# A change to a kernel

A Trainium2 kernel in raw Bass for eight cores. Each change is traced through the code before it is run; then its result is given, and at the end why.

## The inputs

From the reference program:

~~~python
kernel_name = 'mk_prb_d1_jaxref_2048_7d9f79'
def setup_inputs(seed: int = 0):
    np.random.seed(seed)
    _w = jnp.asarray
    def _L0_attn_setup():
        import jax, jax.numpy as jnp
        import numpy as np
        C = 8.0
        B, S, D = (4, 4096, 2048)
        key = jax.random.key(seed)
        k1, k2, k3, k4 = jax.random.split(key, 4)
        x = jax.random.normal(k1, (B, S, D), dtype=jnp.float32)
        std = 1.0 / np.sqrt(D)
        Wa = jax.random.normal(k2, (D, D), dtype=jnp.float32) * std
        Wx = jax.random.normal(k3, (D, D), dtype=jnp.float32) * std
        ba = jnp.zeros((D,), dtype=jnp.float32)
        bx = jnp.zeros((D,), dtype=jnp.float32)
        u = jax.random.uniform(k4, (D,), minval=0.9, maxval=0.999, dtype=jnp.float32)
        Lam = -jnp.log(u ** (-1.0 / C) - 1.0)
        return {'x': x, 'Wa': Wa, 'Wx': Wx, 'ba': ba, 'bx': bx, 'Lam': Lam}
    _L0_attn_in = _L0_attn_setup()
    def _L0_ffn_setup():
        import jax, jax.numpy as jnp
        import numpy as np
        RANK = 64
        SCALING = 1.0 / RANK
        TEMPERATURE = 1.0
        key = jax.random.key(seed)
        k_x, k_a, k_b, k_w = jax.random.split(key, 4)
        B_, S, D = (4, 2048, 2048)
        E, R, O = (8, RANK, 2048)
        x = jax.random.normal(k_x, (B_, S, D), dtype=jnp.float32)
        A = jax.random.normal(k_a, (E, R, D), dtype=jnp.float32) * (1.0 / np.sqrt(D))
        Bw = jax.random.normal(k_b, (E, O, R), dtype=jnp.float32) * 0.02
        Wr = jax.random.normal(k_w, (E, D), dtype=jnp.float32) * (1.0 / np.sqrt(D))
        br = jnp.zeros((E,), dtype=jnp.float32)
        return {'x': x, 'A': A, 'B': Bw, 'Wr': Wr, 'br': br}
    _L0_ffn_in = _L0_ffn_setup()
    _d = {
        "L0_attn_x": _L0_attn_in["x"],
        "L0_attn_Wa": _L0_attn_in["Wa"],
        "L0_attn_Wx": _L0_attn_in["Wx"],
        "L0_attn_ba": _L0_attn_in["ba"],
        "L0_attn_bx": _L0_attn_in["bx"],
        "L0_attn_Lam": _L0_attn_in["Lam"],
        "L0_ffn_A": _L0_ffn_in["A"],
        "L0_ffn_B": _L0_ffn_in["B"],
        "L0_ffn_Wr": _L0_ffn_in["Wr"],
        "L0_ffn_br": _L0_ffn_in["br"],
    }
    _x0 = _d["L0_attn_x"]
    _d["L0_attn_x"] = jax.random.normal(jax.random.fold_in(jax.random.key(seed), 1), (8, 2048, 2048), dtype=_x0.dtype)
    del _x0
    return _d
~~~

## The kernel

This version passes the check below. Parts that the changes do not touch are left out, as marked.

~~~python
import numpy as np
from contextlib import ExitStack
import concourse.bass as bass
import concourse.mybir as mybir
from concourse.bass_utils import run_bass_kernel_spmd
F32 = mybir.dt.float32
BF16 = mybir.dt.bfloat16
F16 = mybir.dt.float16
AF = mybir.ActivationFunctionType
ALU = mybir.AluOpType
AX = mybir.AxisListType.X
S = 2048
D = 2048
ER = 512
EPS = 1e-5
XS = 128.0
NC = 2
NR = 5
LA = 4
# ... lines 20 to 27 left out
class Queue:
    def __init__(self, sem):
        self.sem = sem
        self.items = []
        self.met = {}
    def need(self, toks):
        for t in toks:
            if t is None:
                continue
            if isinstance(t, list):
                self.need(t)
                continue
            sem, v = t
            if self.met.get(id(sem), 0) < v:
                self.met[id(sem)] = v
                self.items.append(("wait", sem.h, v))
    def op(self, name, *args, after=(), inc=True, **kw):
        self.need(after)
        if inc:
            tok = self.sem.bump(1)
            self.items.append(("op", name, args, kw, self.sem.h, 1))
            return tok
        self.items.append(("op", name, args, kw, None, 0))
        return None
    def dma(self, out, in_, sem, after=()):
        self.need(after)
        tok = sem.bump(16)
        self.items.append(("dma", out, in_, sem.h))
        return tok
# ... lines 57 to 61 left out
            "stt": lambda: e.scalar_tensor_tensor,
            "scan": lambda: e.tensor_tensor_scan,
            "copy": lambda: e.tensor_copy, "memset": lambda: e.memset,
# ... lines 65 to 79 left out
def build_nc():
    nc = bass.Bass("TRN2", target_bir_lowering=False)
    def din(name, shape, dt=F32):
        return nc.dram_tensor(name, shape, dt, kind="ExternalInput").ap()
    xin = din("x", [S, D])
    xT = din("xT", [D, S])
    wu = din("wu", [16, 4, 128, 1024])
    apk = din("apk", [D, ER])
    btu = din("btu", [16, 128, 512])
    wr_d = din("wr", [128, 128])
    ba_d = din("ba_t", [128, 16])
    bx_d = din("bx_t", [128, 16])
    lam_d = din("lam_t", [128, 16])
    brb_d = din("brb", [128, 32])
    id_d = din("ident", [128, 128])
# ... lines 95 to 100 stand in the diff
        return Sem(top.enter_context(nc.semaphore(name)))
    def sb(name, shape, dt=F32):
        return top.enter_context(nc.sbuf_tensor(name, shape, dt))
    ident = sb("identf", [128, 128])
    ones = sb("onesf", [128, 128])
    selr = sb("selrf", [128, 8])
    brb = sb("brbf", [128, 32])
    ba = sb("ba_s", [128, 16])
    bx = sb("bx_s", [128, 16])
    lam = sb("lam_s", [128, 16])
    cng = sb("cng", [128, 16])
    epsb = sb("epsb", [128, 1])
    wrhl = sb("wrhl", [128, 512], BF16)
# ... lines 114 to 121 stand in the diff
    g_pr = sb("g_pr", [128, 32])
    g_pm = sb("g_pm", [128, 32])
    g_c1 = sb("g_c1", [128, 32])
    g_c2 = sb("g_c2", [128, 32])
    g_g = sb("g_g", [128, 32])
    g_mx = sb("g_mx", [128, 4])
    g_sm = sb("g_sm", [128, 4])
    g_rc = sb("g_rc", [128, 4])
    g_tm = sb("g_tm", [128, 4])
    xh = [sb(f"xh{j}", [128, 4096], F16) for j in range(7)]
    xl = [sb(f"xl{j}", [128, 4096], F16) for j in range(7)]
# ... lines 133 to 139 stand in the diff
    PE = Queue(newsem("q_pe"))
    ACT = Queue(newsem("q_act"))
    DVE = Queue(newsem("q_dve"))
    POOL = Queue(newsem("q_pool"))
    SP = Queue(newsem("q_sp"))
    def xc(j, kt, lo=False):
        t = xl[j] if lo else xh[j]
        return t[:, kt * 512:kt * 512 + 512]
    def ks(kt):
        return slice(kt * 128, kt * 128 + 128)
    def tcols(c, tb):
        return slice(c * 1024 + tb * 512, c * 1024 + tb * 512 + 512)
    def half(t, j):
        return t[:, j * 512:j * 512 + 512]
    s_cst = newsem("s_cst")
# ... lines 155 to 160 stand in the diff
    s_stg = [newsem(f"s_stg{j}") for j in range(2)]
    x_ok = [[None] * 8 for _ in range(7)]
    x_free = [None] * 7
    row_free = [[None] * 8 for _ in range(7)]
# ... lines 165 to 171 stand in the diff
    for t, d in ((ident, id_d), (ones, on_d), (selr, sel_d), (brb, brb_d),
                 (ba, ba_d), (bx, bx_d), (lam, lam_d)):
        cst = ACT.dma(t[:], d, s_cst)
    wrf = ch[17]
    wr_ld = ACT.dma(wrf[:, 0:128], wr_d, s_ch[17])
    eps_ok = DVE.op("memset", epsb[:], EPS)
    e1 = ACT.op("activation", cng[:], lam[:], AF.Exp, scale=-1.0, after=[cst])
# ... lines 179 to 181 left out
    def wr_view(o):
        return bass.AP(wrhl, o, [[512, 128], [32, 16], [1, 8]])
    wr_src = bass.AP(wrf, 0, [[512, 128], [8, 16], [1, 8]])
    wr1 = ACT.op("activation", wr_view(0), wr_src, AF.Copy, after=[wr_ld, z])
    wr_ok = DVE.op("tensor_tensor", wr_view(8), wr_src, wr_view(0),
                   ALU.subtract, after=[wr_ld, wr1])
# ... lines 188 to 197 stand in the diff
            w.append(st_hist.get("aggr"))
        t = DVE.op("bn_stats", st6[:, 6 * j:6 * j + 6], buf, after=w)
        if j == 3:
            st_hist["aggr"] = DVE.op("bn_aggr", mv[c][:, 2 * i:2 * i + 2],
# ... lines 202 to 346 stand in the diff
        elif kt < 8:
            mh, ml, xt_ok = tmp_view(kt, False), tmp_view(kt, True), tmp_ok[kt]
        else:
            mh, ml, xt_ok = xc(6, kt - 8), xc(6, kt - 8, True), x_ok[6][kt - 8]
        h_mov.append((kt, mh, ml))
        for e in range(4):
            for i, (w, m) in enumerate(((hi, mh), (hi, ml), (lo, mh))):
                p = PE.op("matmul", bank[HB[e]][:], w[:, ks(e)], m,
                          start=(n == 0 and i == 0), stop=(n == 15 and i == 2),
                          skip_group_check=True,
                          after=[a_ok[n], xt_ok,
                                 bank_free[HB[e]] if n == 0 else None],
                          inc=(i == 2 and (e == 3 or n == 15)))
# ... lines 360 to 365 stand in the diff
                    k, m0, m1 = h_mov[n - 3 + g]
                    r = PE.op("matmul", bank[RB][32 * g:32 * g + 32, :],
                              wrhl[:, k * 32:k * 32 + 32], m1 if i else m0,
                              start=(n == 3 and i == 0),
                              stop=(n == 15 and i == 1),
                              skip_group_check=True, tile_position=(0, 32 * g),
                              after=[wr1, wr_ok,
                                     bank_free[RB] if n == 3 else None],
                              inc=(i == 1 and g == 3))
# ... lines 375 to 388 left out
        bank_free[RB] = [lg]
# ... lines 390 to 405 left out
        bank_free[gb] = [t]
# ... lines 407 to 437 left out
    def gated(c, tb, e, buf, free, h_ok, p, gb):
        i = e % 2
        hf = buf["H"][e]
        t = DVE.op("tensor_tensor", hf, hf, bank[gb][:], ALU.mult,
                   after=[h_ok[e], p])
        bank_free[gb] = [t]
# ... lines 444 to 450 stand in the diff
                    after=[h, q])
        free["SG"][i] = [s]
        hg_ok[c, e, tb] = s
        return [h, q, s]
    UNITS = 16
    ITEMS = [(0, "P1"), (0, "P2")]
    for u in range(UNITS):
# ... lines 458 to 463 left out
        ITEMS += [(u, "H2")] if y else []
        if u + 1 < UNITS:
            ITEMS.append((u + 1, "P1"))
        ITEMS += [(u, "H3")] if y else []
        ITEMS += [(u, "P3"), (u, "P4")]
        if u + 1 < UNITS:
            ITEMS.append((u + 1, "P2"))
# ... lines 471 to 477 stand in the diff
    def gate_phase(c, background):
        slot_n[0] = 0
        roles = {0: {"A11": 4, "A12": 5, "A21": 0, "A22": 1, "S1": 2, "S2": 3}}
        for u in range(UNITS):
            p = roles[u]
            roles[u + 1] = {"A11": p["S1"], "A12": p["A11"], "A21": p["A21"],
                            "A22": p["S2"], "S1": p["A12"], "S2": p["A22"]}
        ld, made, idle, split_tok, slot, prod, post = {}, {}, {}, {}, {}, {}, {}
        hg_ld = {}
        def load(u, name, free):
            blk = ("A11", "A12", "A21", "A22").index(name)
            r = roles[u][name]
            ld[u, name] = SP.dma(wf[r][:], wu[u, blk], s_wf[r],
                                 after=[free, wf_free[r]])
            wf_free[r] = []
        def combine(q):
            if q >= NP:
                return
            u, name = ITEMS[q]
            r = roles[u]
            if name == "P6":
                t = DVE.op("tensor_tensor", wf[r["S1"]][:], wf[r["A21"]][:],
                           wf[r["A22"]][:], ALU.add,
                           after=[ld[u, "A21"], ld[u, "A22"],
                                  idle.get((u, "S1")), wf_free[r["S1"]]])
                made[u, "S1"] = t
                made[u, "S2"] = DVE.op("tensor_tensor", wf[r["S2"]][:],
                                       wf[r["S1"]][:], wf[r["A11"]][:],
                                       ALU.subtract,
                                       after=[t, ld[u, "A11"],
                                              idle.get((u, "S2")),
                                              wf_free[r["S2"]]])
                wf_free[r["S1"]] = wf_free[r["S2"]] = []
            if name == "P7":
                made[u, "S3"] = DVE.op("tensor_tensor", wf[r["A21"]][:],
                                       wf[r["A11"]][:], wf[r["A21"]][:],
                                       ALU.subtract, after=[made[u, "S1"]])
            if name == "P3":
                made[u, "S4"] = DVE.op("tensor_tensor", wf[r["A12"]][:],
                                       wf[r["A12"]][:], wf[r["S2"]][:],
                                       ALU.subtract,
                                       after=[made[u, "S2"], split_tok[u, "P2"]])
        def prep(q):
# ... lines 521 to 533 left out
            src, ok = {"P1": ("A11", "A11"), "P2": ("A12", "A12"),
                       "P6": ("S2", "S2"), "P5": ("S1", "S1"),
                       "P7": ("A21", "S3"), "P3": ("A12", "S4"),
                       "P4": ("A22", "A22")}[name]
            tok = ld[u, ok] if ok[0] == "A" else made[u, ok]
# ... lines 539 to 545 stand in the diff
            if n >= UNITS:
                if name == "P4":
                    for x in range(6):
                        wf_free[x] = [h, p, made[u, "S4"]] + split_tok[u, "P3"]
                return
            if name == "P5":
# ... lines 552 to 560 left out
        def product(q):
            u, name = ITEMS[q]
            s = slot[q]
            hi, lo = ring[s][:, 0:1024], ring[s][:, 1024:2048]
            if name[0] == "H":
                kb = int(name[1])
                for o in range(2):
# ... lines 568 to 570 left out
                    for tb in range(2):
                        b = YBK[2 * o + tb]
                        mh, ml = half(hi, tb), half(lo, tb)
                        for i, (wt, m) in enumerate(((bh, mh), (bh, ml), (bl, mh))):
                            p = PE.op("matmul", bank[b][:], wt, m,
                                      start=(kb == 0 and i == 0),
                                      stop=(kb == 3 and i == 2),
                                      skip_group_check=True,
# ... lines 579 to 673 left out
        def finish(hp, blk):
# ... lines 675 to 680 left out
            outs.append((hp, blk, o))
        def stores():
            for hp, blk, o in outs:
                ht = hp + 8 * (blk // 2)
                r = RTB[blk]
                ch_free[r] = [SP.dma(out[ks(ht), tcols(c, blk % 2)], ch[r][:],
# ... lines 687 to 703 stand in the diff
            hp, isx = u // 2, u % 2
            h1, h2 = hp, hp + 8
            if name == "P1":
                copy_out(u, "P1", S1B)
            elif name == "P6":
                copy_out(u, "P6", S2B)
            elif name == "P7":
                copy_out(u, "P7", S1B)
            if not isx:
                if name == "P2":
                    t = add_out(u, "P2", S1B, AB[0])
                    a_t[0] = sig(AB[0], ch[AB[0]][:], ba, h1, t)
                    if hp > 0:
                        scan(hp - 1, 2)
# ... lines 718 to 740 stand in the diff
                    a_t[2] = t
                    for blk, ht in ((0, h1), (3, h2), (1, h1), (2, h2)):
                        a_t[blk] = ACT.op("activation", ch[AB[blk]][:],
# ... lines 744 to 749 stand in the diff
                for blk in range(4):
                    s_t[blk] = ACT.op("activation", ch[SB[blk]][:],
                                      ch[AB[blk]][:], AF.Square,
                                      after=[a_t[blk], ch_free[SB[blk]]])
                    ch_free[SB[blk]] = []
                i_t[0] = i_add
            elif name == "P6":
                for blk in range(4):
# ... lines 758 to 761 left out
                    s_t[blk] = ACT.op("activation", ch[SB[blk]][:],
                                      ch[SB[blk]][:], AF.Sqrt, scale=-1.0,
                                      bias=1.0, after=[s_t[blk]])
# ... lines 765 to 799 left out
        done = [0]
        def step(q):
            combine(q + LA + 1)
            product(q)
            prep(q + LA)
            after_product(q)
            background(q)
            done[0] = q + 1
# ... lines 808 to 1033 stand in the diff
    for b in range(4):
# ... lines 1035 to 1040 stand in the diff
            SP.run(sync)
        @blk.tensor
        def _(tensor):
            PE.run(tensor)
        @blk.scalar
        def _(scalar):
            ACT.run(scalar)
        @blk.vector
        def _(vector):
            DVE.run(vector)
        @blk.gpsimd
        def _(gpsimd):
# ... lines 1053 to 1055 left out
def _prep_shared(inputs):
# ... lines 1057 to 1059 left out
    A = np.asarray(inputs["L0_ffn_A"], f32)
# ... lines 1061 to 1100 left out
~~~

## The check

Each version is built for the chip and then run in the instruction-level simulator with its race detector on. The run must end, and the outputs must be finite and agree with the reference within bounds. A version can fail by a data race, a semaphore race, a deadlock, NaN or inf, wrong values, a read of memory that it has not written, or a refusal by the build. The simulator fills memory that was never written with NaN and refuses most reads of bytes that still belong to an earlier tile. The race detector takes semaphore waits and drains, with what follows from them, as order. Queue order serves between TensorE's matmuls and transposes, except in the row-tile case below; on another engine it does not order a compute instruction's write after an earlier compute instruction's read, whatever the distance. It also counts as data races, when nothing orders them, two engines on one PSUM bank and 32-partition quadrant, reads included; two matmuls from different row tiles of one tiling mode into one bank and quadrant; and two Pool instructions in which different Q7 cores both read or both write the same 16 partitions, the cores being counted from each operand's start partition. A wait on an engine's compute instruction covers its earlier compute instructions. Most reads of SBUF or PSUM bytes last written under another tensor's name are refused, padding included.

## Change 1, to the kernel above

~~~diff
--- before.py
+++ after.py
@@ -95,6 +95,8 @@
     on_d = din("ones", [128, 128])
     sel_d = din("selr", [128, 8])
     out = nc.dram_tensor("out", [D, S], F32, kind="ExternalOutput").ap()
+    ad = nc.dram_tensor("ad", [16, 128, 1024], BF16, kind="Internal").ap()
+    xnd = nc.dram_tensor("xnd", [D, 1024], F32, kind="Internal").ap()
     hgd = nc.dram_tensor("hgd", [2, 4, 128, 2048], BF16, kind="Internal").ap()
     top = ExitStack()
     def newsem(name):
@@ -114,8 +116,10 @@
     car = sb("car", [128, 16])
     st6 = sb("st6", [128, 24])
     mv = [sb(f"mv{c}", [128, 16]) for c in range(NC)]
-    sd = sb("sd", [128, 4])
-    rs = sb("rs", [128, 4])
+    sd = sb("sd", [128, 8])
+    rs = sb("rs", [128, 8])
+    rsx = sb("rsx", [128, 8])
+    nbx = sb("nbx", [128, 8])
     g_lt = sb("g_lt", [128, 32])
     g_ls = sb("g_ls", [128, 32])
     g_ex = sb("g_ex", [128, 32])
@@ -133,7 +137,7 @@
     ring = [sb(f"ring{j}", [128, 2048], BF16) for j in range(NR)]
     btb = sb("btb", [128, 2048], BF16)
     wf = [sb(f"wf{j}", [128, 1024]) for j in range(6)]
-    ch = [sb(f"ch{j}", [128, 512]) for j in range(18)]
+    ch = [sb(f"ch{j}", [128, 512]) for j in range(19)]
     aux = [sb(f"aux{j}", [128, 512]) for j in range(2)]
     bank = [top.enter_context(nc.psum_tensor(f"pb{j}", [128, 512], F32))
             for j in range(8)]
@@ -155,6 +159,9 @@
     s_wf = [newsem(f"s_wf{j}") for j in range(6)]
     s_wh = [newsem(f"s_wh{j}") for j in range(12)]
     s_ch = [newsem(f"s_ch{j}") for j in range(18)]
+    s_ar = [newsem(f"s_ar{j}") for j in range(16)]
+    s_ad = [newsem(f"s_ad{j}") for j in range(16)]
+    s_nd = [newsem(f"s_nd{j}") for j in range(2)]
     s_out = [newsem(f"s_out{j}") for j in range(4)]
     s_rg = [newsem(f"s_rg{j}") for j in range(NR)]
     s_aux = [newsem(f"s_aux{j}") for j in range(2)]
@@ -165,7 +172,7 @@
     hg_ok = {}
     wf_free = [[] for _ in range(6)]
     ring_free = [[] for _ in range(NR)]
-    ch_free = [[] for _ in range(18)]
+    ch_free = [[] for _ in range(19)]
     aux_free = [[], []]
     bank_free = [[] for _ in range(8)]
     btb_free = []
@@ -188,10 +195,6 @@
     ch_free[17] = [wr_ok]
     sq0 = ACT.op("activation", sd[:, 0:1], epsb[:], AF.Sqrt, after=[eps_ok])
     st_hist = {}
-    def stat_load(c, i, j, buf, sem, free):
-        row = c * 1024 + i * 128
-        return SP.dma(buf, xin[row:row + 128, j * 512:j * 512 + 512], sem,
-                      after=[free])
     def stat_sum(c, i, j, buf, ld):
         w = [ld]
         if j == 0:
@@ -202,145 +205,186 @@
                                      st6[:], after=[t])
             st_hist[(c, i)] = st_hist["aggr"]
         return t
-    BM, BR = 0, 2
-    def bcast_tile(c, tb, i, dgm, dgr, free):
-        k = 8 * tb + 2 * i
-        t = ACT.op("activation", sd[:, i:i + 1], mv[c][:, k + 1:k + 2], AF.Sqrt,
-                   bias=epsb[:], after=[st_hist[(c, 4 * tb + i)], sq0,
-                                        st_hist.get("dg")])
-        m = DVE.op("tensor_scalar", dgm[:, ks(i)], ident[:], mv[c][:, k:k + 1],
-                   None, ALU.mult, after=[cst, free, st_hist[(c, 4 * tb + i)]])
-        r = DVE.op("reciprocal", rs[:, i:i + 1], sd[:, i:i + 1], after=[t])
-        r = DVE.op("tensor_scalar", dgr[:, ks(i)], ident[:], rs[:, i:i + 1], XS,
-                   ALU.mult, ALU.mult, after=[r])
-        if i == 3:
-            st_hist["dg"] = r
-        PE.op("matmul", bank[BM][:, ks(i)], ones[:], dgm[:, ks(i)], start=True,
-              stop=True, skip_group_check=True, after=[cst, m, bank_free[BM]],
-              inc=False)
-        return PE.op("matmul", bank[BR][:, ks(i)], ones[:], dgr[:, ks(i)],
-                     start=True, stop=True, skip_group_check=True,
-                     after=[r, bank_free[BR]])
-    def bcast_end(p):
-        m = DVE.op("copy", aux[0][:], bank[BM][:], after=[p, aux_free[0]])
-        r = ACT.op("activation", aux[1][:], bank[BR][:], AF.Copy,
-                   after=[p, aux_free[1]])
-        bank_free[BM], bank_free[BR] = [m], [r]
+    BCM, BCR = ch[7], ch[18]
+    def bcast_diag(c, tb, free):
+        w = [st_hist[(c, 4 * tb + 3)], st_hist.get("dg"), cst, free]
+        var = bass.AP(mv[c], 8 * tb + 1, [[16, 128], [2, 4]])
+        t = ACT.op("activation", sd[:, 0:4], var, AF.Sqrt, bias=epsb[:], after=w)
+        r = DVE.op("reciprocal", rs[:, 0:4], sd[:, 0:4], after=[t])
+        for i in range(4):
+            k = 8 * tb + 2 * i
+            DVE.op("tensor_scalar", BCM[:, ks(i)], ident[:], mv[c][:, k:k + 1],
+                   None, ALU.mult, after=w)
+            r = DVE.op("tensor_scalar", BCR[:, ks(i)], ident[:], rs[:, i:i + 1],
+                       XS, ALU.mult, ALU.mult, after=[r])
+        st_hist["dg"] = r
+        return r
+    def bcast(dg):
+        for b, d in ((4, BCM), (5, BCR)):
+            for i in range(4):
+                p = PE.op("matmul", bank[b][:, ks(i)], ones[:], d[:, ks(i)],
+                          start=True, stop=True, skip_group_check=True,
+                          after=[cst, dg, bank_free[b]], inc=(i == 3))
+        m = DVE.op("copy", BCM[:], bank[4][:], after=[p])
+        r = ACT.op("activation", BCR[:], bank[5][:], AF.Copy, after=[p])
+        bank_free[4], bank_free[5] = [m], [r]
         return [m, r]
     wh = [half(wf[j // 2], j % 2) for j in range(12)]
-    CX = (13, 14, 15, 16, 17)
-    XB = {j: wh[j] for j in range(8)}
-    XB.update({12 + j: ch[b][:] for j, b in enumerate(CX)})
-    xb_sem = {j: s_wh[j] for j in range(8)}
-    xb_sem.update({12 + j: s_ch[b] for j, b in enumerate(CX)})
-    POOLS = [list(range(8)), list(range(8)) + [12, 13, 14, 15, 16],
-             [12, 13, 14, 15, 16, 4, 5, 6, 7]]
-    xb_free = {j: [] for j in XB}
-    xb_idle = list(XB)
-    def xb_next(pool):
-        b = next(j for j in xb_idle if j in POOLS[pool])
-        xb_idle.remove(b)
+    XB = wh[:8]
+    xb_free = {j: [] for j in range(8)}
+    xb_idle = list(range(8))
+    def xb_next():
+        b = xb_idle.pop(0)
         return b, XB[b]
     def xb_give(b, toks):
         xb_free[b] = list(toks)
         xb_idle.append(b)
-    def split(src, ready, j, kt, extra=()):
-        w = [ready, x_free[j], row_free[j][kt], list(extra)]
+    def split(src, ready, j, kt):
+        w = [ready, x_free[j], row_free[j][kt]]
         t = ACT.op("activation", xc(j, kt), src, AF.Copy, after=w)
-        p = POOL.op("tensor_tensor", xc(j, kt, True), src, xc(j, kt),
-                    ALU.subtract, after=w + [t])
+        p = DVE.op("tensor_tensor", xc(j, kt, True), src, xc(j, kt),
+                   ALU.subtract, after=w + [t])
         x_ok[j][kt] = [t, p]
         return [t, p]
-    def x_load(pool, c, tb, kt):
-        b, v = xb_next(pool)
-        ld = SP.dma(v, xT[ks(kt), tcols(c, tb)], xb_sem[b], after=[xb_free[b]])
-        return b, v, ld
-    def x_norm(v, ld, bc):
-        t = DVE.op("tensor_tensor", v, v, aux[0][:], ALU.subtract, after=[ld, bc])
-        return DVE.op("tensor_tensor", v, v, aux[1][:], ALU.mult, after=[t])
-    x1_ld = {}
-    def x_first_load(c, n):
-        x1_ld[n] = x_load(0, c, 0, KORD[n])
-    def x_first(c, n, bc):
-        kt = KORD[n]
-        b, v, ld = x1_ld[n]
-        t = x_norm(v, ld, bc)
-        xb_give(b, split(v, t, 0 if kt < 8 else 4, kt % 8))
-        aux_free[0] = aux_free[1] = [t]
     TMP = (3, 4, 5, 6, 7, 8, 9, 10)
     tmp_ok = [None] * 8
     chx = [t[:].bitcast(F16) for t in ch]
     def tmp_view(kt, lo):
         return half(chx[TMP[kt]], 1 if lo else 0)
-    held = {}
-    x2_ld = {}
-    def x_second_load(c, kt):
-        pool = 1 if kt < 6 else 2
-        x2_ld[kt] = (x_load(pool, c, 1, kt), x_load(pool, c, 1, kt + 8))
-    def x_second(c, kt, bc):
-        pool = 1 if kt < 6 else 2
-        (b1, B12, l1), (b2, B22, l2) = x2_ld[kt]
-        n1 = x_norm(B12, l1, bc)
-        n2 = x_norm(B22, l2, bc)
-        aux_free[0] = aux_free[1] = [n2]
+    def combos(kt, B12, n1, B22, n2):
         w = [n1, ch_free[TMP[kt]]]
         t = ACT.op("activation", tmp_view(kt, False), B12, AF.Copy, after=w)
-        p12 = POOL.op("tensor_tensor", tmp_view(kt, True), B12,
-                      tmp_view(kt, False), ALU.subtract, after=w + [t])
-        tmp_ok[kt] = [t, p12]
+        d12 = DVE.op("tensor_tensor", tmp_view(kt, True), B12,
+                     tmp_view(kt, False), ALU.subtract, after=w + [t])
+        tmp_ok[kt] = [t, d12]
         s22 = split(B22, n2, 6, kt)
-        b3, T1 = xb_next(pool)
+        b3, T1 = xb_next()
         q = DVE.op("tensor_tensor", T1, B12, xc(0, kt), ALU.subtract,
                    after=[n1, xb_free[b3], x_ok[0][kt]])
         q = DVE.op("tensor_tensor", T1, T1, xc(0, kt, True), ALU.subtract, after=[q])
-        sT1 = split(T1, q, 5, kt)
-        b4, T3 = xb_next(pool)
+        b4, T3 = xb_next()
         q3 = DVE.op("tensor_tensor", T3, B22, B12, ALU.subtract,
                     after=[n1, n2, xb_free[b4]])
-        xb_give(b1, [t, p12, q3])
-        b5, T2 = xb_next(pool)
+        sT1 = split(T1, q, 5, kt)
+        b5, T2 = xb_next()
         q2 = DVE.op("tensor_tensor", T2, B22, T1, ALU.subtract,
                     after=[n2, q, xb_free[b5]])
-        b6, X3 = xb_next(pool)
+        xb_give(b4, split(T3, q3, 2, kt))
+        xb_give(b3, sT1 + [q2])
+        b6, X3 = xb_next()
         q4 = DVE.op("tensor_tensor", X3, xc(4, kt), T2, ALU.subtract,
                     after=[q2, xb_free[b6], x_ok[4][kt]])
         q5 = DVE.op("tensor_tensor", X3, X3, xc(4, kt, True), ALU.add, after=[q4])
+        xb_give(b5, split(T2, q2, 1, kt) + [q4])
         xb_give(b6, split(X3, q5, 3, kt))
-        xb_give(b2, s22 + [q2])
-        xb_give(b3, sT1 + [q2])
-        held[kt] = (b4, T3, q3, b5, T2, q2, q4)
-    def x_third(kt):
-        b4, T3, q3, b5, T2, q2, q4 = held[kt]
-        xb_give(b5, split(T2, q2, 1, kt, [a_done[2 * kt]]) + [q4])
-        xb_give(b4, split(T3, q3, 2, kt, [a_done[2 * kt + 1]]))
+        return [t, d12, q3], s22 + [q2, q3]
+    XN = {0: (2, 5), 1: (1, 3)}
+    land_free = [[] for _ in range(6)]
+    land = {}
+    xn_ok = {}
+    tr_done = {}
+    def xn_tile(tb, i, hf):
+        t = (xh if i < 2 else xl)[XN[tb][hf]]
+        return bass.AP(t, 0, [[4096, 128], [1, 4096]]).bitcast(F32).rearrange(
+            "p (k c) -> p k c", k=8)[:, :, (i % 2) * 128:(i % 2) * 128 + 128]
+    def land_load(p):
+        f = p % 6
+        row = (p // 2) * 128
+        land[p] = SP.dma(wf[f][:], xin[row:row + 128,
+                                       (p % 2) * 1024:(p % 2) * 1024 + 1024],
+                         s_wf[f], after=[land_free[f]])
+    def norm_tile(i):
+        for j in range(4):
+            p = 2 * i + j // 2
+            a = stat_sum(0, i, j, half(wf[p % 6], j % 2), land[p])
+        a = st_hist[(0, i)]
+        t = ACT.op("activation", sd[:, i:i + 1], mv[0][:, 2 * i + 1:2 * i + 2],
+                   AF.Sqrt, bias=epsb[:], after=[a, sq0])
+        r = DVE.op("reciprocal", rs[:, i:i + 1], sd[:, i:i + 1], after=[t])
+        r = DVE.op("tensor_scalar", rsx[:, i:i + 1], rs[:, i:i + 1], XS, None,
+                   ALU.mult, after=[r])
+        r = DVE.op("stt", nbx[:, i:i + 1], mv[0][:, 2 * i:2 * i + 1], -1.0,
+                   rsx[:, i:i + 1], ALU.mult, ALU.mult, after=[r])
+        for h in range(2):
+            p = 2 * i + h
+            t = ACT.op("activation", xn_tile(i // 4, i % 4, h),
+                       wf[p % 6][:].rearrange("p (k c) -> p k c", k=8),
+                       AF.Identity, scale=rsx[:, i:i + 1], bias=nbx[:, i:i + 1],
+                       after=[r])
+            land_free[p % 6] = [t]
+        xn_ok[i // 4, i % 4] = t
+    def transposed(tb, kt, b):
+        for i in range(4):
+            p = PE.op("matmul", bank[b][:, ks(i)],
+                      xn_tile(tb, i, kt // 8)[:, kt % 8, :], ident[:],
+                      start=True, stop=True, skip_group_check=True,
+                      after=[cst, xn_ok[tb, i], bank_free[b]], inc=(i == 3))
+        row_free[XN[tb][kt // 8]][kt % 8] = p
+        return p
+    def x_first0(n):
+        kt = KORD[n]
+        b = n % 3
+        p = transposed(0, kt, b)
+        bank_free[b] = split(bank[b][:], p, 0 if kt < 8 else 4, kt % 8)
+    def x_second0(kt):
+        p1 = transposed(1, kt, 0)
+        p2 = transposed(1, kt + 8, 2)
+        b, B12 = xb_next()
+        t = ACT.op("activation", B12, bank[0][:], AF.Copy, after=[p1, xb_free[b]])
+        bank_free[0] = [t]
+        f1, f2 = combos(kt, B12, t, bank[2][:], p2)
+        xb_give(b, f1)
+        bank_free[2] = f2
+    nd_ok = {}
+    x1_ld, x2_ld = {}, {}
+    def xn_load(tb, kt):
+        b, v = xb_next()
+        ld = SP.dma(v, xnd[ks(kt), tb * 512:tb * 512 + 512], s_wh[b],
+                    after=[xb_free[b], nd_ok[tb, kt]])
+        return b, v, ld
+    def x_first1(n):
+        kt = KORD[n]
+        b, v, ld = x1_ld[n]
+        xb_give(b, split(v, ld, 0 if kt < 8 else 4, kt % 8))
+    def x_second1_load(kt):
+        x2_ld[kt] = (xn_load(1, kt), xn_load(1, kt + 8))
+    def x_second1(kt):
+        (b1, B12, l1), (b2, B22, l2) = x2_ld[kt]
+        f1, f2 = combos(kt, B12, l1, B22, l2)
+        xb_give(b1, f1)
+        xb_give(b2, f2)
     KORD = [k for i in range(8) for k in (i, i + 8)]
     HB = (4, 5, 6, 7)
     RB = 3
     AST = (0, 1, 2)
-    a_ld, a_ok, a_done = {}, {}, {}
-    def a_view(n, lo):
-        t = xl[1 + n % 2] if lo else xh[1 + n % 2]
-        r = n // 2
-        return t[:].bitcast(BF16)[:, r * 512:r * 512 + 512]
+    rg = [half(r[:].bitcast(F32), j) for r in ring for j in range(2)]
+    btf = btb[:].bitcast(F32)
+    AR = [x.bitcast(BF16) for x in
+          rg[0:4] + wh[8:12] + [half(btf, 0), half(btf, 1)] + rg[4:10]]
+    a_ld, a_ok, a_done, ad_ok = {}, {}, {}, {}
+    ar_free = [[] for _ in range(16)]
     def a_load(n):
         f = AST[n % 3]
         kt = KORD[n]
         a_ld[n] = SP.dma(ch[f][:], apk[ks(kt), :], s_ch[f], after=[ch_free[f]])
     def a_row(n):
         f = AST[n % 3]
-        w = [a_ld[n], x_free[1 + n % 2]]
-        t = ACT.op("activation", a_view(n, False), ch[f][:], AF.Copy, after=w)
-        p = POOL.op("tensor_tensor", a_view(n, True), ch[f][:],
-                    a_view(n, False), ALU.subtract, after=w + [t])
+        hi, lo = half(AR[n], 0), half(AR[n], 1)
+        w = [a_ld[n], ar_free[n]]
+        t = ACT.op("activation", hi, ch[f][:], AF.Copy, after=w)
+        p = DVE.op("tensor_tensor", lo, ch[f][:], hi, ALU.subtract, after=w + [t])
         ch_free[f] = [t, p]
         a_ok[n] = [t, p]
+        ad_ok[n] = POOL.dma(ad[n], AR[n], s_ad[n], after=[t, p])
+    def a_again(n):
+        a_ok[n] = [SP.dma(AR[n], ad[n], s_ar[n], after=[ad_ok[n], ar_free[n]])]
     h_mov = []
     h_done = {}
     def h_step(c, tb, n):
         kt = KORD[n]
         if n == 0:
             h_mov.clear()
-        hi, lo = a_view(n, False), a_view(n, True)
+        hi, lo = half(AR[n], 0), half(AR[n], 1)
         if tb == 0:
             j = 0 if kt < 8 else 4
             mh, ml, xt_ok = xc(j, kt % 8), xc(j, kt % 8, True), x_ok[j][kt % 8]
@@ -360,6 +404,7 @@
                 if n == 15 and i == 2:
                     h_done[e] = p
         a_done[n] = p
+        ar_free[n] = [p] + ([ad_ok[n]] if c == 0 else [])
         if n % 4 == 3:
             for i in range(2):
                 for g in range(4):
@@ -444,7 +489,7 @@
         sg = buf["SG"][i]
         hi, lo = half(sg, 0), half(sg, 1)
         h = ACT.op("activation", hi, hf, AF.Copy, after=[t, free["SG"][i]])
-        q = POOL.op("tensor_tensor", lo, hf, hi, ALU.subtract,
+        q = DVE.op("tensor_tensor", lo, hf, hi, ALU.subtract,
                     after=[t, h, free["SG"][i]])
         o = hgd[c, e].rearrange("p (w t n) -> p w t n", w=2, t=2)[:, :, tb, :]
         s = ACT.dma(o, sg.rearrange("p (w n) -> p w n", w=2), s_stg[i],
@@ -471,7 +516,7 @@
     NP = len(ITEMS)
     B_, C_ = 2, 3
     S1B, S2B = 0, 1
-    AB, IB, SB, XSB, RTB = (2, 3, 4, 5), (6, 6, 7, 8), (9, 10, 11, 12), 13, (14, 15, 16, 17)
+    AB, IB, SB, XSB, RTB = (2, 3, 4, 5), (6, 6, 13, 8), (9, 10, 11, 12), 13, (14, 15, 16, 17)
     YBK = (4, 5, 6, 7)
     slot_n = [0]
     car_ok = {}
@@ -539,7 +584,7 @@
             hi, lo = ring[s][:, 0:1024], ring[s][:, 1024:2048]
             w = [tok, ring_free[s]]
             h = ACT.op("activation", hi, wf[r[src]][:], AF.Copy, after=w)
-            p = POOL.op("tensor_tensor", lo, wf[r[src]][:], hi, ALU.subtract,
+            p = DVE.op("tensor_tensor", lo, wf[r[src]][:], hi, ALU.subtract,
                         after=w + [h])
             split_tok[u, name] = [h, p]
             n = u + 1
@@ -687,17 +732,17 @@
                                      s_out[blk], after=[o])]
             outs.clear()
         def bt_load(hp, o):
-            ch_t = SP.dma(aux[o][:], btu[hp + 8 * o], s_aux[o], after=[aux_free[o]])
-            bt_ld[o] = ch_t
+            bt_ld[o] = SP.dma(ch[XSB][:], btu[hp + 8 * o], s_ch[XSB],
+                              after=[ch_free[XSB]])
         bt_ld = {}
         def bt_split(hp, o):
             hi = btb[:, o * 1024:o * 1024 + 512]
             lo = btb[:, o * 1024 + 512:o * 1024 + 1024]
             w = [bt_ld[o], btb_free]
-            h = ACT.op("activation", hi, aux[o][:], AF.Copy, after=w)
-            p = POOL.op("tensor_tensor", lo, aux[o][:], hi, ALU.subtract,
-                        after=w + [h])
-            aux_free[o] = [h, p]
+            h = ACT.op("activation", hi, ch[XSB][:], AF.Copy, after=w)
+            p = DVE.op("tensor_tensor", lo, ch[XSB][:], hi, ALU.subtract,
+                       after=w + [h])
+            ch_free[XSB] = [h, p]
             bt_ok[hp] = bt_ok.get(hp, []) + [h, p]
         def after_product(q):
             u, name = ITEMS[q]
@@ -718,23 +763,24 @@
                         finish(hp - 1, 0)
                         finish(hp - 1, 1)
                 elif name == "P6":
-                    bt_load(hp, 0)
-                    bt_load(hp, 1)
                     if hp > 0:
                         scan(hp - 1, 3)
                         finish(hp - 1, 2)
+                        bt_load(hp, 0)
                 elif name == "P5":
-                    bt_split(hp, 0)
                     if hp > 0:
                         finish(hp - 1, 3)
+                    else:
+                        bt_load(hp, 0)
                 elif name == "P7":
                     t = add_out(u, "P7", S1B, AB[3])
                     a_t[3] = sig(AB[3], ch[AB[3]][:], ba, h2, t)
                     stores()
+                    bt_split(hp, 0)
+                    bt_load(hp, 1)
                 elif name == "P3":
                     t = add_out(u, "P3", S2B, AB[1])
                     a_t[1] = sig(AB[1], ch[AB[1]][:], ba, h1, t)
-                    bt_split(hp, 1)
                 elif name == "P4":
                     t = sig(AB[2], bank[u % 2][:], ba, h2, prod[u, "P4"])
                     bank_free[u % 2] = [t]
@@ -744,6 +790,7 @@
                                           ch[AB[blk]][:], AF.Exp,
                                           scale=cng[:, ht:ht + 1],
                                           after=[a_t[blk], cng_ok])
+                    bt_split(hp, 1)
                 return
             if name == "P2":
                 i_add = add_out(u, "P2", S1B, IB[0])
@@ -808,226 +855,228 @@
         def begin():
             load(0, "A11", None)
             load(0, "A12", None)
-        def rest_of_phase():
-            load(0, "A21", None)
-            load(0, "A22", None)
-            combine(2)
-            for q in range(done[0], NP):
-                step(q)
         return begin, prep, product, after_product, load, combine, step
     def half_b(ap):
         return ap.bitcast(BF16)
-    rg = [half(r[:].bitcast(F32), j) for r in ring for j in range(2)]
-    def g_buf1():
-        w = rg[4:10] + [ch[11][:], ch[12][:]]
-        f = [ring_free[2 + j // 2] for j in range(6)] + [ch_free[11], ch_free[12]]
+    def g_bufs(blocks, f):
+        w = [ch[j][:] for j in blocks]
         b = {"LG": w[0], "H": w[1:5], "GX": w[5], "SG": [half_b(w[6]), half_b(w[7])]}
         fr = {"LG": f[0], "H": f[1:5], "GX": f[5], "SG": [f[6], f[7]]}
         return b, fr
-    def g_buf2():
-        w = [ch[j][:] for j in (6, 7, 8, 9, 10, 11, 12, 13)]
-        hd = [h_done[e] for e in range(5)]
-        f = [ch_free[j] + hd for j in (6, 7, 8, 9, 10, 11, 12, 13)]
-        b = {"LG": w[0], "H": w[1:5], "GX": w[5], "SG": [half_b(w[6]), half_b(w[7])]}
-        fr = {"LG": f[0], "H": f[1:5], "GX": f[5], "SG": [f[6], f[7]]}
-        return b, fr
-    AH = 3
-    XH = 4
-    def bcast_all(c, tb, pool):
-        b0, dm = xb_next(pool)
-        b1, dr = xb_next(pool)
-        for i in range(4):
-            p = bcast_tile(c, tb, i, dm, dr, xb_free[b0] + xb_free[b1])
-        xb_give(b0, [p])
-        xb_give(b1, [p])
-        return bcast_end(p)
-    bc1, bc2 = [None], [None]
-    fed = {"xl": 0, "x": 0, "al": 0, "a": 0}
-    def feed_loads(c, xl_, al_):
-        while True:
-            xm = min(xl_, 16, fed["x"] + 6)
-            am = min(al_, 16, fed["a"] + 3)
-            if fed["xl"] < xm and (fed["xl"] <= fed["al"] or fed["al"] >= am):
-                x_first_load(c, fed["xl"])
-                fed["xl"] += 1
-            elif fed["al"] < am:
-                a_load(fed["al"])
-                fed["al"] += 1
-            else:
-                return
-    def feed(c, xl_, x_, al_, a_):
-        feed_loads(c, xl_, al_)
-        x_, a_ = min(x_, fed["xl"]), min(a_, fed["al"])
-        while fed["x"] < x_ or fed["a"] < a_:
-            if fed["x"] < x_ and (fed["x"] <= fed["a"] or fed["a"] >= a_):
-                x_first(c, fed["x"], bc1[0])
-                fed["x"] += 1
-            else:
-                a_row(fed["a"])
-                fed["a"] += 1
-        feed_loads(c, xl_, al_)
-    ST2 = (11, 12, 14, 15)
+    GB1 = (11, 12, 13, 14, 15, 16, 17, 2)
+    GB2 = (6, 7, 8, 9, 10, 11, 12, 13)
     def x_and_h(c, gp):
         begin, prep, product, after_product, load, combine, step = gp
-        if c == 0:
-            begin()
         for n in range(16):
             if c == 0:
-                b = ST2[n % 4]
-                ld = stat_load(0, 4 + n // 4, n % 4, ch[b][:], s_ch[b], ch_free[b])
-                feed(c, n + XH + 4, n + XH, n + AH + 3, n + AH)
-                ch_free[b] = [stat_sum(0, 4 + n // 4, n % 4, ch[b][:], ld)]
+                if n < 4:
+                    for p in (10 + 2 * n, 11 + 2 * n):
+                        if p < 16:
+                            land_load(p)
+                if n + 4 < 16:
+                    a_load(n + 4) if n + 4 >= 3 else None
+                if n < 4:
+                    norm_tile(4 + n)
+                if n == 1:
+                    for k in (4, 5, 6, 7):
+                        ar_free[k] = list(land_free[4 + (k - 4) // 2])
+                if n == 3:
+                    for j in range(8):
+                        xb_free[j] = list(land_free[j // 2])
+                if n + 2 < 16:
+                    x_first0(n + 2)
+                if n + 2 < 16:
+                    a_row(n + 2)
+                if n == 10:
+                    x_second0(0)
+                if n == 13:
+                    x_second0(1)
             else:
-                feed(c, n + 8 + 6, n + 8, n + AH + 3, n + AH)
-                if n == 8:
-                    bc2[0] = bcast_all(c, 1, 1)
-                if n in (9, 10):
-                    x_second_load(c, n - 9)
-                if n == 12:
-                    x_second(c, 0, bc2[0])
+                if n + 10 < 16:
+                    x1_ld[n + 10] = xn_load(0, KORD[n + 10])
+                if n + 6 < 16:
+                    x_first1(n + 6)
+                if n + 6 < 16:
+                    a_again(n + 6)
+                if n in (8, 11, 14):
+                    x_second1_load((n - 8) // 3)
+                if n in (10, 13):
+                    x_second1((n - 10) // 3)
             h_step(c, 0, n)
-        if c == 0:
-            for b in (14, 15):
-                xb_free[b - 1] = list(ch_free[b])
-            x_second_load(0, 0)
-            x_second_load(0, 1)
-            bc2[0] = bcast_all(c, 1, 1)
-            x_second(c, 0, bc2[0])
-        buf, free = g_buf1()
+        buf, free = g_bufs(GB1, [list(ch_free[j]) for j in GB1])
         lg, hok = h_out(buf, free)
         gts = None
         for n in range(16):
             kt = n // 2
-            if n % 2 == 0:
-                if kt > 0:
-                    x_third(kt - 1)
-                if kt + 2 < 8:
-                    x_second_load(c, kt + 2)
-                if kt + 1 < 8:
-                    x_second(c, kt + 1, bc2[0])
-                if kt == 7:
-                    for w in (0, 1):
-                        wf_free[w] = xb_free[2 * w] + xb_free[2 * w + 1]
-                    load(0, "A21", None)
-                    load(0, "A22", None)
+            if n % 2 == 0 and kt + 2 < 8:
+                if c == 0:
+                    x_second0(kt + 2)
+                else:
+                    x_second1(kt + 2)
+                    if kt + 3 < 8:
+                        x_second1_load(kt + 3)
+            if n == 12:
+                for w in range(4):
+                    wf_free[w] = xb_free[2 * w] + xb_free[2 * w + 1]
+                load(0, "A21", None)
+                load(0, "A22", None)
             h_step(c, 1, n)
+            if n == 8:
+                wf_free[4] = ar_free[4] + ar_free[5]
+                wf_free[5] = ar_free[6] + ar_free[7]
+                begin()
             if n == 3:
                 gts = gates(logits_t(buf, lg, 1), 1)
-            if n in (6, 8, 10, 12):
-                e = (n - 6) // 2
+            if n in (5, 7, 9, 11):
+                e = (n - 5) // 2
                 last = gated(c, 0, e, buf, free, hok,
                              gate_rows(e, gts, buf, free, 1), 1)
-            if n == 5:
-                prep(0)
-            if n == 9:
-                prep(1)
-            if n == 11:
-                product(0)
-                after_product(0)
-        x_third(7)
-        for w in (2, 3):
-            wf_free[w] = xb_free[2 * w] + xb_free[2 * w + 1]
-        for j, b in enumerate(CX):
-            ch_free[b] = ch_free[b] + xb_free[12 + j]
+            if n in (11, 13):
+                s = (n - 11) // 2
+                ring_free[s] = ar_free[2 * s] + ar_free[2 * s + 1]
+                prep(s)
+        for s in (2, 3, 4):
+            ring_free[s] = ar_free[6 + 2 * s] + ar_free[7 + 2 * s]
+        btb_free[:] = ar_free[8] + ar_free[9]
         al = last + free["SG"][0] + free["SG"][1] + free["GX"] + [gts]
-        for s in (2, 3, 4):
-            ring_free[s] = list(al)
-        ch_free[11] = ch_free[12] = list(al)
+        for j in GB1:
+            ch_free[j] = list(al)
         hd = [h_done[e] for e in range(5)]
         for b in TMP:
             ch_free[b] = ch_free[b] + hd
     def tail_gates(c):
-        buf, free = g_buf2()
+        buf, free = g_bufs(GB2, [list(ch_free[j]) for j in GB2])
         lg, hok = h_out(buf, free)
         st = {}
         def run(q):
-            if q == 1:
+            if q == 0:
                 st["g"] = gates(logits_t(buf, lg, 4), 4)
-            elif q in (2, 3, 4, 5):
-                e = q - 2
+            elif q in (1, 2, 3, 4):
+                e = q - 1
                 last = gated(c, 1, e, buf, free, hok,
                              gate_rows(e, st["g"], buf, free, 4), 4)
                 if e == 3:
                     al = last + free["SG"][0] + free["SG"][1] + free["GX"]
-                    for j in range(6, 14):
+                    for j in GB2:
                         ch_free[j] = list(al)
         return run
-    ST_LD = ("P2", "P6", "P5", "P7", "P3")
-    st_n = {"ld": 0, "sum": 0}
-    st_tok = {}
-    def later_stats(q):
-        u, name = ITEMS[q]
-        lds = u % 2 == 1 and name in ST_LD
-        sums = (u % 2 == 1 and name in ("P5", "P7", "P3", "P4")) or \
-            (u % 2 == 0 and u > 0 and name == "P2")
-        if sums and st_n["sum"] < st_n["ld"]:
-            n = st_n["sum"]
-            b = n % 2
-            aux_free[b] = [stat_sum(1, n // 4, n % 4, aux[b][:], st_tok[n])]
-            st_n["sum"] += 1
-        if lds and st_n["ld"] < 32:
-            n = st_n["ld"]
-            b = n % 2
-            st_tok[n] = stat_load(1, n // 4, n % 4, aux[b][:], s_aux[b], aux_free[b])
-            st_n["ld"] += 1
+    todo = [("st", n) for n in range(32)]
+    norms = {tb: [(tb, kt) for kt in KORD] for tb in range(2)}
+    loaded = []
+    aux_at = [0, 0]
+    bc = {"tb": 0, "stage": 0, "tok": None, "last": []}
+    def later_tokens(t, wa):
+        while loaded and loaded[0][2] <= t - 2:
+            task, b, _, ld = loaded.pop(0)
+            if task[0] == "st":
+                n = task[1]
+                aux_free[b] = [stat_sum(1, n // 4, n % 4, aux[b][:], ld)]
+                aux_at[b] = t
+            else:
+                _, tb, kt = task
+                v = aux[b][:]
+                q = DVE.op("tensor_tensor", v, v, BCM[:], ALU.subtract,
+                           after=[ld, bc["tok"]])
+                q = DVE.op("tensor_tensor", v, v, BCR[:], ALU.mult, after=[q])
+                bc["last"] = [q]
+                nd_ok[tb, kt] = POOL.dma(xnd[ks(kt), tb * 512:tb * 512 + 512], v,
+                                         s_nd[b], after=[q])
+                aux_free[b] = [nd_ok[tb, kt]]
+                aux_at[b] = t + 2
+        tb = bc["tb"]
+        if bc["stage"] == 1:
+            bc["tok"] = bcast(bc["dg"])
+            bc["stage"] = 2
+        elif bc["stage"] == 0 and tb < 2 and wa and (1, 4 * tb + 3) in st_hist:
+            bc["dg"] = bcast_diag(1, tb, bc["last"] + ch_free[7])
+            bc["stage"] = 1
+        elif bc["stage"] == 2 and not norms[tb] and \
+                not any(x[0][0] == "nm" for x in loaded):
+            bc["tb"], bc["stage"] = tb + 1, 0
+        for b in range(2):
+            if aux_at[b] > t or any(x[1] == b for x in loaded):
+                continue
+            tb = bc["tb"]
+            if bc["stage"] == 2 and norms[tb]:
+                _, kt = norms[tb].pop(0)
+                ld = SP.dma(aux[b][:], xT[ks(kt), tcols(1, tb)], s_aux[b],
+                            after=[aux_free[b]])
+                loaded.append((("nm", tb, kt), b, t, ld))
+            elif todo:
+                task = todo.pop(0)
+                n = task[1]
+                row = 1024 + (n // 4) * 128
+                ld = SP.dma(aux[b][:], xin[row:row + 128,
+                                           (n % 4) * 512:(n % 4) * 512 + 512],
+                            s_aux[b], after=[aux_free[b]])
+                loaded.append((task, b, t, ld))
     tails = {}
+    bgt = [0]
     def bg0(q):
         tails[0](q)
-        later_stats(q)
         u, name = ITEMS[q]
+        if q >= 6 and not (bc["tb"] == 2):
+            later_tokens(bgt[0], u % 2 == 0 and name != "P1")
+            bgt[0] += 1
         if u == UNITS - 1:
             if name == "P7":
                 for j in range(8):
                     xb_free[j] = list(wf_free[j // 2])
-                bc1[0] = bcast_all(1, 0, 0)
-                for k in fed:
-                    fed[k] = 0
-                feed(1, 6, 0, 0, 0)
+                for n in range(8):
+                    x1_ld[n] = xn_load(0, KORD[n])
             if name == "H2":
-                feed(1, 6, 1, 0, 0)
+                x_first1(0)
             if name == "H3":
-                feed(1, 8, 3, 0, 0)
+                for s in (0, 1):
+                    ar_free[2 * s] = ar_free[2 * s + 1] = list(ring_free[s])
+                for n in (4, 5, 6, 7):
+                    ar_free[n] = list(wf_free[4 + (n - 4) // 2])
+                ar_free[8] = ar_free[9] = list(btb_free)
+                for n in range(4):
+                    a_again(n)
+                x_first1(1)
             if name == "P3":
-                feed(1, 11, 5, 3, 1)
+                for n in (2, 3, 4):
+                    x_first1(n)
+                for n in (8, 9):
+                    x1_ld[n] = xn_load(0, KORD[n])
+                for n in (4, 5):
+                    a_again(n)
+            if name == "P4":
+                x_first1(5)
+                for s in (2, 3, 4):
+                    ar_free[6 + 2 * s] = ar_free[7 + 2 * s] = list(ring_free[s])
     def bg1(q):
         tails[1](q)
-    for n in range(16):
-        b = n % 12
-        ld = stat_load(0, n // 4, n % 4, wh[b], s_wh[b],
-                       st_hist.get(("wh", b)))
-        st_hist["ld", n] = ld
-        if n >= 4:
-            m = n - 4
-            st_hist["wh", m % 12] = stat_sum(0, m // 4, m % 4, wh[m % 12],
-                                             st_hist["ld", m])
-    for m in range(12, 16):
-        st_hist["wh", m % 12] = stat_sum(0, m // 4, m % 4, wh[m % 12],
-                                         st_hist["ld", m])
-    for b in range(8):
-        xb_free[b] = [st_hist["wh", b]]
-    for w in (4, 5):
-        wf_free[w] = [st_hist["wh", 2 * w], st_hist["wh", 2 * w + 1]]
-    feed(0, 3, 0, 2, 0)
+    def go_on(gp):
+        begin, prep, product, after_product, load, combine, step = gp
+        combine(2)
+        for q in range(2, LA):
+            combine(q + 1)
+            prep(q)
+        combine(LA)
+        for q in range(NP):
+            step(q)
+    for p in range(6):
+        land_load(p)
+    for n in range(3):
+        a_load(n)
     for i in range(4):
-        p = bcast_tile(0, 0, i, ch[16][:], ch[17][:], ch_free[17])
-    xb_free[15] = xb_free[16] = [p]
-    bc1[0] = bcast_end(p)
+        norm_tile(i)
+        for p in (6 + 2 * i, 7 + 2 * i):
+            if p < 10:
+                land_load(p)
+    a_row(0)
+    x_first0(0)
+    a_load(3)
+    x_first0(1)
+    a_row(1)
     gp0 = gate_phase(0, bg0)
     x_and_h(0, gp0)
     tails[0] = tail_gates(0)
-    def go_on(gp):
-        begin, prep, product, after_product, load, combine, step = gp
-        combine(2)
-        for q in range(2, LA + 1):
-            combine(q + 1)
-            prep(q)
-        for q in range(1, NP):
-            step(q)
     go_on(gp0)
-    for j, b in enumerate(CX):
-        xb_free[12 + j] = list(ch_free[b])
+    xb_idle.sort()
     gp1 = gate_phase(1, bg1)
-    gp1[0]()
     x_and_h(1, gp1)
     tails[1] = tail_gates(1)
     go_on(gp1)
@@ -1035,6 +1084,10 @@
         SP.need([(s_out[b], s_out[b].n)])
     for i in range(2):
         SP.need([(s_stg[i], s_stg[i].n)])
+    for i in range(16):
+        POOL.need([(s_ad[i], s_ad[i].n)])
+    for i in range(2):
+        POOL.need([(s_nd[i], s_nd[i].n)])
     with nc.Block("all") as blk:
         @blk.sync
         def _(sync):
~~~

### Trace

1. Hunks in order.
- DRAM: `ad`, `xnd` added.
- SBUF: `sd`/`rs` widened to 8, `rsx`, `nbx` added, `ch` grows to 19 buffers.
- Semaphores: `s_ar`, `s_ad` (16 each), `s_nd` (2).
- LayerNorm: `stat_load` and `bcast_tile` go; `bcast_diag`, `bcast` use `ch[7]`, `ch[18]`, banks 4 and 5. Chunk 0 is normalised by rows and transposed on TensorE through banks 0 to 2; chunk 1 is read from `xnd`.
- A rows: moved from `xh`/`xl` 1 and 2 to `AR` (ring, `wf` 4 and 5, `btb`).
- Splits: the lo part moves from POOL to DVE.
- `IB[2]` goes from 7 to 13; `bt_load` uses `ch[13]`.
- Gate buffers become `GB1`, `GB2`; `later_tokens` replaces `later_stats`.
- `go_on` is rewritten with `range(2, LA)`, an extra `combine(LA)`, and steps from 0.

2. Space, in bytes per partition. `xh`+`xl` 114688, ring 20480, `btb` 4096, `wf` 24576, `ch` 19*2048 = 38912, `aux` 4096: 206848. The small tensors are 512+512+32+128+256+4+1024+64+96+128+128, eight `g_` tiles 1024 and four small ones 64: 3972. The total is 210820. The Trainium skill's SBUF page gives about 208 KiB usable, 212992. It fits with about 2,000 spare.

3. Does the land ring reuse `wf` too early? The loads p=0..5 fill wf0..5. `norm_tile(0)` frees 0 and 1, then p=6,7 load; tile 1 frees 2 and 3, then 8,9. In `x_and_h`, n=0 loads 10,11 into wf4,5 after tile 2's `land_free`; n=1 loads 12,13 and n=2 loads 14,15. At n=1, after `norm_tile(5)`, `ar_free[4..7]` takes `land_free[4]`, `[5]`, and `a_row(4)` comes at n=2. The token is ACT's, and ACT waited on DVE's `nbx`, which follows the `bn_stats` reads. Ordered.

4. Transposes. `xn_tile` views xh/xl as 2048 F32 = 8 rows of 256, so row k occupies the bytes of `xc(j, k)`. tb 0 sits in x2 and x5, tb 1 in x1 and x3. `x_second0(0)` at n=10 overwrites row 0 of x5, x2, x1 and x3. `row_free` holds the transpose token for each: KORD[0]=0 and KORD[1]=8 were issued long before, and rows of x1, x3 are set by `transposed(1, ...)` in the same call. `split` waits on `row_free[j][kt]`, which closes it. `B22` in bank 2 is read by ACT first, and DVE's subtract waits `[t]`; the later DVE reads follow it. `bank_free[2] = f2` contains both engines.

5. `later_tokens` timing, t = q-6. Stats load two per two steps; st15 is summed at t=16, q=22, which is (2,P7), so the diag is issued there and `bcast` at t=17. Norms load at 18, 22, ..., 46; the remaining 14 stats at 50..62, summed by 64. The next allowed `wa` step is q=73, t=67. Second norms load at 68..96 and end at t=98, q=104, below 144. Every `nd_ok` key exists. Banks 4 and 5 at that point lie outside the H accumulation; the body of `finish` is left out. BCR's rewrite follows `bc["last"]`, waited on by DVE.

6. `s_nd[b]`: the next increment follows a load that waited on `aux_free[b] = [nd_ok]`, so two are never in flight. `s_ad` gets one DMA each, and `s_ar` one.

7. AR release. `begin()` at n=8 of tb 1 uses `ar_free[4..7]`, whose readers (n=4..7) are issued. Ring 0 and 1 are rows 0..3, released before n=11. `ring_free[2..4]` takes rows 10..15 after the loop. At the end of phase 0, items 140 and 141 use slots 0 and 1, matching the H3 restore; slots 2 to 4 are restored at P4.

8. Now `go_on` with LA = 4. Calls made: `combine(2)`; q=2: `combine(3)`, `prep(2)`; q=3: `combine(4)`, `prep(3)`; then `combine(LA)` = `combine(4)` again; then `step(0)`: `combine(5)`, `product(0)`, `prep(4)`. The old version ran `combine(2)`, then 3, 4, 5, and step 1 began at 6: each once. Item 4 is combined twice here.

9. Does item 4 matter? Items 0 and 1 are (0,P1), (0,P2). The lines that build P6, P5, P7 are left out, but the printed remainder starts at H2, P1 of u+1, P3, P4, so for u=0, without H items, these three are indices 2..4. P7's combine reads `made[u, "S1"]`, so P6 precedes it. For hp=0 `bt_load(hp, 0)` sits at P5 and `bt_split(hp, 0)` at P7 reads `bt_ld[0]`, so P5 precedes P7. Item 4 is P7.

10. Is a repeat guarded or harmless? `combine` has only `if q >= NP: return`. Its P7 branch is in place: `wf[r["A21"]]` = `wf[A11]` - `wf[A21]`. The first run leaves A11-A21; the second gives A11-(A11-A21) = A21. `prep(4)`, afterwards, splits the unsubtracted A21 for P7 of unit 0. Values are wrong on every schedule, in both phases.

11. Is the second run ordered after the first? Its only wait is `after=[made[u, "S1"]]`, a q_dve value already in `met`, so `need` emits nothing. Between the two stands `prep(3)` for P5: its DVE subtract waits on `h` of ACT, which waits on `made[0, "S1"]` and ring release, both earlier than the first S3 op. The visible lines give DVE no wait that covers the first S3 write; lines 552 to 560 are left out, but they follow the printed P5 branch in `prep`. The second op therefore reads and rewrites wf0 after a DVE write with no semaphore between. The Trainium skill's Vector engine page says the DRAIN does not make a same-engine read-after-write safe, and the check does not count DVE queue order here. The code elsewhere passes such tokens, as in `after=[t, ld[u, "A11"], ...]` for S2.

12. `IB[2] = 13` shares `ch[13]` with XSB; `bt_load` waits `ch_free[XSB]`. The scan lines are left out, so nothing is concluded.

13. Weighing: the doubled `combine(4)` is certain. Its unordered DVE rewrite of wf0 is met at the start of phase 0's products, long before any output comparison could show the wrong A21. The forecast is a data race, with wrong values behind it.

Verdict before the run: it fails with a data race (chance of passing: 4 in 100).

### Result

The version failed with a data race.

~~~text
RaceCondition: Single-core race (core 0)
READ(wf0) without proper synchronization with prior op WRITE(wf0) which is DVE instruction #236, but this READ is only synchronized with DVE instructions through #234.
Prior Instruction I-11506 : DVE TensorTensor out=[dt.float32@wf0_set:[[1024, 128], [1, 1024]]] in=[dt.float32@wf4_set:[[1024, 128], [1, 1024]], dt.float32@wf0_set:[[1024, 128], [1, 1024]]] op=AluOpType.subtract  update:S[q_dve]++1
Current Instruction I-11511 : DVE TensorTensor out=[dt.float32@wf0_set:[[1024, 128], [1, 1024]]] in=[dt.float32@wf4_set:[[1024, 128], [1, 1024]], dt.float32@wf0_set:[[1024, 128], [1, 1024]]] op=AluOpType.subtract  update:S[q_dve]++1
~~~

## Trying a fix

Steps 8 to 11 found this fault. The second `combine(4)` comes from `combine(LA)` in `go_on`: DVE #236 (I-11506) is the first S3 write of wf0, I-11511 the repeat, ordered only through #234. A repair must run item 4 once; an added wait would keep step 10's wrong values.

~~~diff
--- before.py
+++ after.py
@@ -1055,5 +1055,4 @@
             combine(q + 1)
             prep(q)
-        combine(LA)
         for q in range(NP):
             step(q)
~~~

Without the extra call, `go_on` combines 2, 3, 4 and `step(0)` goes on with 5, so each item is combined once and `prep(4)` splits A11 - A21. Space and counts stay as they were. The remaining risk is a fault that the early stop hid: `ch[13]` shared by `IB[2]` and `XSB`, whose scan lines are left out, or the release of buffers between the two phases. The printed tokens there appear complete, so a pass is somewhat more likely. Chance of passing: 70 in 100.

The patched version failed with a data race.

~~~text
RaceCondition: Single-core race (core 0)
WRITE(ch13) without proper synchronization with prior op WRITE(ch13) that updates s_ch13 to 16, but this WRITE only waited on s_ch13 >= 0. The prior op is SDMA packets on HWDGE queue of SP (qSPDynamicHW) engines 0,1,2,3,4,5,6,7,8,9,10,11,12,13,14,15 (#40 on engine 0).
Prior Instruction I-135 :  SP DMACopy out=[dt.float32@ch13_set:[[512, 128], [1, 512]]] in=[dt.float32@btu_set:[[512, 128], [1, 512]]] queue=qSPDynamicHW mode=Copy oob_is_err=True cce_op=AluOpType.bypass single_packet=False ant_dge_precooked=True  update:S[s_ch13]+=16
Current Instruction I-9377 : ACT Activation out=[dt.bfloat16@ch13_set:[[1024, 128], [1, 512]]] in=[dt.float32@ch8_set:[[512, 128], [1, 512]], 0, 1, 0] func=ActivationFunctionType.Copy  update:S[q_act]++1
~~~

### A second try, on top of the first

The first fault is gone, and another one that it hid now shows. The ACT write I-9377, from ch8 to ch13, is `gated` for e = 1 with `GB2`: H[1] is `ch[8]` and SG[1] is `ch[13]`. `tail_gates` uses these buffers from q = 0 to 4 and puts `al` into `ch_free` only at q = 4. For hp = 0, `bt_load(hp, 0)` at P5 (q = 3) takes `XSB`, also 13, on the stale `ch_free[13]`; `bt_split` and the next `bt_load` follow at P7 (q = 4). The change moved these loads from `aux` to `ch[13]` while `GB2` kept it. The gates need another block for SG[1]. `ch[18]` holds `BCR` only from about q = 22 of phase 0 and is idle in phase 1; a token alone would not untangle the interleaved uses.

~~~diff
--- before.py
+++ after.py
@@ -865,5 +865,5 @@
         return b, fr
     GB1 = (11, 12, 13, 14, 15, 16, 17, 2)
-    GB2 = (6, 7, 8, 9, 10, 11, 12, 13)
+    GB2 = (6, 7, 8, 9, 10, 11, 12, 18)
     def x_and_h(c, gp):
         begin, prep, product, after_product, load, combine, step = gp
~~~

`ch[13]` then belongs to the B-table loads during q = 3 and 4, whose `ch_free[13]` is the `al` of `GB1`. `bcast_diag` waits on `ch_free[7]`, which receives the same `al` as block 18, and the ACT write of `ch[18]` in phase 1 follows a DVE token later than every reader of `BCR`. No space is added. Left-out scan lines sharing `ch[13]` with `IB[2]`, and the handover to phase 1, remain the risk. Chance of passing: 70 in 100.

The patched version passed the check.

The run confirms the two edits together, not on a chip. The second cures its fault: `ch[13]` is left to the B-table loads, and `ch[18]` is idle while the phase 0 gates run. It adds no wait and takes back no part of the change. The first try's remark that the printed tokens appear complete was false: `ch_free[13]` had no token of the gates when `bt_load` copied it. In the second try only the first B-table load waits on the `al` of `GB1`; the load at q = 4 waits on the tokens of `bt_split`. Its safety before `bcast_diag` rests on `ch_free[7]` getting the same `al` as `ch_free[18]`; naming both would be plainer. Starting the B-table loads after the gates might also serve, but it was not run, and the lines that set when the tables are needed are partly left out.

## Why change 1 failed

First fault: the in-place combine of P7 waits only on `made[u, "S1"]`, already met, so `need` emits nothing. The rule is the checker's: waits and drains give order, DVE queue order does not. Before the change each item was combined once.

Second fault: a free list orders a new user only after the uses already entered in it when the new user is queued. `tail_gates` copies its lists at the start and enters `al` only after its last expert, so anything queued in between must keep off those blocks or be ordered against the gates' uses, earlier and later, by tokens of its own. Before the change the B tables were loaded into `aux`, which is not among the blocks of `g_buf2`.

A chip would be harmed by the repeat's arithmetic even in strict order (not run). Staleness is less certain: the Vector page says DRAIN does not protect a same-engine read-after-write, but that one intervening DVE op removed it when measured, and `prep(3)` puts one there.

The trace in hindsight. Steps 8 to 11 decided the first result: the second `combine(4)`, the in-place subtract and the already-met wait. The recounts hold: 210820 bytes, and the schedule of step 5 with norms at 18 to 46 and 68 to 96. Steps 5, 7 and 9 rest partly on left-out item lines; the first message settles step 9's item by its buffers. Step 12 stopped early: printed lines put `ch[13]` in `GB2` as a staging buffer, used by `gated` for e = 1 and 3 at q = 2 and 4, while `bt_load(hp, 0)` at q = 3 waits on a `ch_free` older than those uses. The run of the first try showed that fault, and the patched version gives the gates `ch[18]` in that place.

To carry over. When a prologue that feeds a look-ahead pipeline is rewritten, list every index passed to a stage that updates a buffer in place, through the first steady step, and check that each occurs once. When a load moves to another buffer, look for users that copied its free list and have not yet given the buffer back.
